# A change to a kernel

A Trainium2 kernel in raw Bass. Each change is traced through the code before it is run; then its result is given, and at the end why.

## The inputs

The reference program's inputs, by name, type and shape:

~~~text
x: float32 [1024, 512]
src: int32 [16384]
dst: int32 [16384]
L0_gnn_Wq: float32 [512, 512]
L0_gnn_bq: float32 [512]
L0_gnn_Wk: float32 [512, 512]
L0_gnn_bk: float32 [512]
L0_gnn_Wv: float32 [512, 512]
L0_gnn_bv: float32 [512]
L0_mix_W_in: float32 [512, 512]
L0_mix_b_in: float32 [512]
L0_mix_W_q: float32 [64, 4]
L0_mix_W_k: float32 [64, 4]
L0_mix_W_v: float32 [64, 64]
L0_mix_W_out: float32 [512, 512]
L0_mix_b_out: float32 [512]
L0_ffn_weight: float32 [512, 512]
L0_ffn_bias: float32 [512]
L1_gnn_Wq: float32 [2, 512, 512]
L1_gnn_bq: float32 [2, 512]
L1_gnn_Wk: float32 [2, 512, 512]
L1_gnn_Wv: float32 [2, 512, 512]
L1_gnn_Wo: float32 [2, 512, 512]
L1_gnn_bo: float32 [2, 512]
L1_gnn_W1: float32 [2, 256, 512]
L1_gnn_b1: float32 [2, 256]
L1_gnn_W2: float32 [2, 512, 256]
L1_gnn_b2: float32 [2, 512]
L1_gnn_g1: float32 [2, 512]
L1_gnn_beta1: float32 [2, 512]
L1_gnn_g2: float32 [2, 512]
L1_gnn_beta2: float32 [2, 512]
L1_gnn_ln_g: float32 [512]
L1_gnn_ln_b: float32 [512]
L1_mix_Wqkv: float32 [512, 1536]
L1_mix_Wout: float32 [512, 512]
L1_mix_bout: float32 [512]
L1_ffn_and_w1: float32 [160, 160]
L1_ffn_and_b1: float32 [160]
L1_ffn_and_w2: float32 [160, 160]
L1_ffn_and_b2: float32 [160]
L1_ffn_or_w1: float32 [160, 160]
L1_ffn_or_b1: float32 [160]
L1_ffn_or_w2: float32 [160, 160]
L1_ffn_or_b2: float32 [160]
L1_ffn_xor_w1: float32 [160, 160]
L1_ffn_xor_b1: float32 [160]
L1_ffn_xor_w2: float32 [160, 160]
L1_ffn_xor_b2: float32 [160]
~~~

## The kernel

This version passes the check below. Parts that the changes do not touch are left out, as marked.

~~~python
import numpy as np
import concourse.bass as bass
from concourse import mybir
from contextlib import ExitStack
N = 1024
D = 512
E = 16384
P = 128
TT = N // P
FC = D // P
EC = E // P
H = 8
DH = D // H
R = 4
L = 2
# ... lines 16 to 19 left out
EPS = 1e-5
NO_EDGE = -1e30
# ... lines 22 to 105 left out
        for step, i in attention_order():
# ... lines 107 to 148 left out
def build(nc, a, out):
# ... lines 150 to 154 left out
    with ctx:
        def sb(name, shape, dt=fp32):
            return ctx.enter_context(nc.sbuf_tensor(name, shape, dt))
        def sem(name):
            return ctx.enter_context(nc.semaphore(name))
        X = sb("X", [P, TT, D])
        xn_at = nc.sbuf_base
        XN = sb("XN", [P, TT, D])
        xt_at = nc.sbuf_base
        XT = sb("XT", [P, FC, N])
# ... lines 165 to 168 left out
        KR = sb("KR", [P, 2, N])
        KS0 = nc.alloc_sbuf_tensor_at("KS0", [P, 2, N], fp32r, offset=ks_at)
        ag_at = nc.sbuf_base
        AG = sb("AG", [P, FC, N])
# ... lines 173 to 178 left out
        SM = sb("SM", [P, 2, N])
# ... lines 180 to 188 left out
        st = sb("st", [P, TT, 6])
        mv = sb("mv", [P, TT, 2])
        rstd = sb("rstd", [P, TT])
# ... lines 192 to 195 left out
        bns = sb("bns", [P, 8])
# ... lines 197 to 199 left out
        ag, kr = flat(AG), flat(KR)
# ... lines 201 to 252 left out
        ucol, wcol, crow = rl[:, 8:12], bns[:, 0:4], bns[:]
# ... lines 254 to 269 left out
        zT = SM[:, 0, :]
        PTr = PT[:, 0:8192].rearrange("p (b e s n) -> p b e s n", b=2, e=2, s=TT)
        SMs = [SM[:, 0, :], SM[:, 1, :], PT[:, 8192:9216], PT[:, 9216:10240]]
        GV = XN
# ... lines 274 to 278 left out
        YS = SM[:].rearrange("p a b -> p (a b)")
# ... lines 280 to 283 left out
        W1r = nc.alloc_sbuf_tensor_at("W1r", [P, 3 * GE], fp32r, offset=qs_at + 4 * 512)
        bits = ag[:, 0:512].rearrange("p (t j n) -> p t j n", t=TT, j=4)
        m16 = ag[:, 512:544].rearrange("p (t j) -> p t j", t=TT)
        i16 = ag[:, 544:560]
        i16m = ag[:, 560:576]
        flags = ag[:, 576:608].rearrange("p (t j) -> p t j", t=TT)
        ysel = ag[:, 608:656].rearrange("p (t r k) -> p t r k", t=TT, r=2)
        pick = ag[:, 656:680].rearrange("p (t k) -> p t k", t=TT)
        res = ag[:, 688:704].rearrange("p (t r) -> p t r", t=TT)
# ... lines 293 to 298 stand in the diff
        w_loaded = [sem(f"w_loaded{s}") for s in range(WSLOTS)]
        row_loaded = [sem(f"row_loaded{s}") for s in range(2)]
        x_loaded = [sem(f"x_loaded{j}") for j in range(4)]
        idx_loaded, cols_loaded, bd_loaded, nib_loaded = (
            sem(n) for n in ("idx_loaded", "cols_loaded", "bd_loaded", "nib_loaded"))
        const_made, bd_cleared, blk_made, i16_made = (
            sem(n) for n in ("const_made", "bd_cleared", "blk_made", "i16_made"))
        pool_link, dve_link = sem("pool_link"), sem("dve_link")
        bounds_made, onehot_ready, onehot_used, mm_bounds = (
            sem(n) for n in ("bounds_made", "onehot_ready", "onehot_used", "minmax_made"))
        sums_made, bnd_made = sem("prefix_sums_made"), sem("bnd_made")
        wqn_loaded, wkn_loaded, bias_rows_loaded, wcol_made, ucol_made = (
            sem(n) for n in ("wqn_loaded", "wkn_loaded", "bias_rows_loaded", "wcol_made", "ucol_made"))
        v_loaded, mixrows_loaded, ones_row_made, x_var, x_std, x_shift_made = (
            sem(n) for n in ("v_loaded", "mixrows_loaded", "ones_row_made", "x_var", "x_std", "x_shift_made"))
        wq_rounded, m_rounded, m0_split, wv_rounded, wv_split, x0_rounded, keys_normed = (
            sem(n) for n in ("wq_rounded", "m_rounded", "m0_split", "wv_rounded", "wv_split", "x0_rounded", "keys_normed"))
        counts_floored, logs_taken, mask_made = sem("counts_floored"), sem("logs_taken"), sem("mask_made")
        negm_made, masked0, probs0 = sem("negm_made"), sem("masked0"), sem("probs0")
        rows_normed, var_ready, std_ready = sem("rows_normed"), sem("var_ready"), sem("std_ready")
        keys_max_ready, keys_exp, queries_shifted, queries_exp, queries_normed = (
            sem(n) for n in ("keys_max_ready", "keys_exp", "queries_shifted", "queries_exp", "queries_normed"))
        x2_var, x2_std, x2_shift_made = (sem(n) for n in ("x2_var", "x2_std", "x2_shift_made"))
        wstat, wsign, wmean, ffn_row = sem("w_sums"), sem("w_signs"), sem("w_mean"), sem("ffn_row_used")
        kneg, kexp, x1_biased = sem("min_ready"), sem("elu_exp"), sem("x1_biased")
        probs, recips, bn_ready, state_ready, act_chunk_ready = (
            sem(n) for n in ("probs", "recips", "bn_ready", "state_ready", "act_chunk_ready"))
        q_rounded, q_split, k_rounded, sel_made = (sem(n) for n in ("q_rounded", "q_split", "k_rounded", "sel_made"))
        v0_rounded, q0_rounded, p0_rounded = (sem(n) for n in ("v0_rounded", "q0_rounded", "p0_rounded"))
        xT_rounded, w_rounded, w_split, x_whole, ffn_made, ffn_added, z_cleared = (
            sem(n) for n in ("xT_rounded", "w_rounded", "w_split", "x_whole", "ffn_made", "ffn_added", "z_cleared"))
# ... lines 330 to 335 stand in the diff
        def evacuated(name, i):
            engine = JOBS[INDEX[(name, i)]][1]
            return {"dve": dve_evacuated, "act": act_evacuated, "dve_xT": xT_evacuated}[engine], EVAC_COUNT[(name, i)]
        def full(eng, name, i):
            eng.wait_ge(psum_full, INDEX[(name, i)] + 1)
            return slot_of(name, i)
        def done(eng, name, i):
            eng.wait_ge(*evacuated(name, i))
# ... lines 344 to 352 left out
        def row_ready(eng, name):
            n = ROWS.index(name)
            eng.wait_ge(row_loaded[n % 2], 16 * (n // 2 + 1))
# ... lines 356 to 367 left out
        for l in range(L):
            LAST_USE.update({f"gv{l}": (f"gv{l}", 3), f"gq{l}": (f"q{l}g", H - 1), f"gk{l}": (f"k{l}g", 3),
                             f"go{l}": (f"wo{l}", 3), f"w12{l}": (f"f{l}", 3)})
        block = ctx.enter_context(nc.Block())
        @block.sync
        def _(sp):
            sp.dma_start(idx_i, a["idx"]).then_inc(idx_loaded, 16)
            def load_row(n):
                sp.dma_start(BC[:, n % 2, :], a["rows"][n:n + 1, :].broadcast_to([P, D])).then_inc(row_loaded[n % 2], 16)
# ... lines 377 to 388 left out
            for j in range(4):
                sp.dma_start(X[:, 2 * j:2 * j + 2, :], x_v[:, 2 * j:2 * j + 2, :]).then_inc(x_loaded[j], 16)
            sp.dma_start(bias_rows, a["brows"].unsqueeze(0).broadcast_to([P, 2, D])).then_inc(bias_rows_loaded, 16)
# ... lines 392 to 403 left out
            sp.wait_ge(psum_full, INDEX[(f"rsum_bc{L - 1}g", H // 2 - 1)] + 1)
# ... lines 405 to 418 left out
            sp.dma_start(b2bc, a["nb2"].broadcast_to([P, 3])).then_inc(nib_loaded, 16)
            sp.wait_ge(stored, 32)
        @block.gpsimd
        def _(pool):
            links = [0]
            def link(ins):
                links[0] += 1
                ins.then_inc(pool_link, 1)
                pool.wait_ge(pool_link, links[0])
# ... lines 428 to 471 left out
            def add_ffn(j):
                xs = X[:, 2 * j:2 * j + 2, :]
                pool.wait_ge(ffn_made, j + 1)
                nc.gpsimd.tensor_tensor(xs, xs, SM[:, j % 2, :].rearrange("p (t d) -> p t d", t=2), ALU.add).then_inc(ffn_added, 1)
            def rest_of_weight(n):
                name = SPLIT_WEIGHTS[n]
                pool.wait_ge(w_rounded, n + 1)
                nc.gpsimd.tensor_tensor(WL[WSLOT[name]][:], wtile(name), ROUNDED[name][:].bitcast(fp32),
                                        ALU.subtract).then_inc(w_split, 1)
# ... lines 481 to 544 left out
        def _(act):
# ... lines 546 to 549 left out
            def take_std(n, c0=0, c1=TT):
                act.wait_ge(var_ready, n)
                nc.scalar.activation(rstd[:, c0:c1], rstd[:, c0:c1], ACT.Sqrt).then_inc(std_ready, 1)
# ... lines 553 to 562 left out
            for at, name in ((0, "mk"), (64, "mq")):
                for e in range(2):
                    dst = bd_flat[e * DH:(e + 1) * DH, at + R * e:at + R * e + 4 * 104].rearrange("p (c x) -> p c x", x=104)[:, :, 0:R]
                    act.dma_start(dst, a[name].unsqueeze(1).broadcast_to([DH, FC, R])).then_inc(bd_loaded, 16)
            for e in range(2):
                act.dma_start(bdv[e * DH:(e + 1) * DH, e * DH:(e + 1) * DH], a["mv"]).then_inc(bd_loaded, 16)
            src = full(act, "wqk", 0)
            nc.scalar.activation(wqkR[:, :, 0:96], src[:, 0:384].rearrange("p (c n) -> p c n", c=FC), ACT.Copy).then_inc(wq_rounded, 1)
            for hf in range(2):
                half = slice(hf * 4, hf * 4 + 4)
                act.wait_ge(x_var, hf + 1)
                nc.scalar.activation(rstd[:, half], rstd[:, half], ACT.Sqrt).then_inc(x_std, 1)
                act.wait_ge(x_shift_made, hf + 1)
                for t in range(hf * 4, hf * 4 + 4):
                    nc.scalar.activation(XN[:, t, :], X[:, t, :], ACT.Identity, bias=xshift[:, t:t + 1],
                                         scale=rstd[:, t:t + 1]).then_inc(rows_normed, 1)
            act.wait_ge(wcol_made, 1)
            nc.scalar.activation(wqkR[:, :, 96], wcol, ACT.Copy).then_inc(wq_rounded, 1)
            for j in range(2):
                src = full(act, "M", j)
                nc.scalar.activation(MR[:, 2 * j:2 * j + 2, :], src.rearrange("p (c n) -> p c n", c=2), ACT.Copy,
                                     scale=float(D) ** -0.5).then_inc(m_rounded, 1)
            for j in range(4):
                src = full(act, "xT0", j).rearrange("p (c n) -> p c n", c=FC)
                nc.scalar.activation(X0R[:, :, 2 * j * P:2 * (j + 1) * P], src, ACT.Copy).then_inc(x0_rounded, 1)
            copy_out(bcol, "b0", 0, lambda s: s[0:97, 0:1])
            act.wait_ge(v_loaded, 16)
            nc.scalar.activation(WVR[:], wv0, ACT.Copy).then_inc(wv_rounded, 1)
            src = full(act, "kq", 0)
            done(act, "b0", 0)
            nc.scalar.activation(kqT, src[0:97, :], ACT.Identity, bias=bcol, scale=1.0).then_inc(act_evacuated, 1)
            act.wait_ge(keys_max_ready, 1)
            nc.scalar.activation(kqT[0:32, :], kqT[0:32, :], ACT.Exp, bias=kmax, scale=1.0, accum_out=ksum).then_inc(keys_exp, 1)
            def round_query(i):
                src = full(act, "q0", i)
                act.wait_ge(ucol_made, 1)
                nc.scalar.activation(Q0R[:, i, :], src, ACT.Identity, bias=ucol[:, i:i + 1],
                                     scale=1.0).then_inc(q0_rounded, 1)
# ... lines 601 to 607 left out
            nc.scalar.activation(kx, src[0:32, 0:D], ACT.Copy, scale=krec).then_inc(act_evacuated, 1)
            copy_out(qsT[0:32, :], "qsT", 0, lambda s: s[0:32, :])
            four32 = lambda s: s[:, 0:128].rearrange("p (c n) -> p c n", c=FC)
            for t in range(TT):
                copy_out(MASK[:, t, :], "counts", t)
                for name, i in BETWEEN[t]:
# ... lines 614 to 619 left out
                    elif name == "v0":
                        src = full(act, "v0", i).rearrange("p (t d) -> p t d", t=2)
                        nc.scalar.activation(V0R[:, 2 * i:2 * i + 2, :], src, ACT.Copy).then_inc(v0_rounded, 1)
# ... lines 623 to 627 left out
            for n in range(TT + LAG0 + 1):
# ... lines 629 to 631 left out
                if n >= 1 and n - 1 < TT:
                    i = n - 1
                    act.wait_ge(masked0, i + 1)
                    nc.scalar.activation(SM[:, i % 2, :], SM[:, i % 2, :], ACT.Exp, bias=nm[:, i:i + 1], scale=-1.0,
                                         accum_out=ls[:, 0, i:i + 1]).then_inc(probs0, 1)
                i = n - LAG0
                if 0 <= i < TT:
# ... lines 639 to 641 left out
                    nc.scalar.activation(P0R[:].rearrange("p s n -> p (s n)"), src, ACT.Copy).then_inc(p0_rounded, 1)
                if n == TT:
                    act.wait_ge(wmean, 1)
                    wf = wtile("ffn")
                    nc.scalar.activation(WL[WSLOT["ffn"]][:], wf, ACT.Sign, bias=tiny[:, 2:3], scale=1.0).then_inc(wsign, 1)
# ... lines 647 to 654 left out
            def normalise_pair(j):
                pair = slice(2 * j, 2 * j + 2)
                act.wait_ge(x2_var, j + 1)
                nc.scalar.activation(rstd[:, pair], rstd[:, pair], ACT.Sqrt).then_inc(x2_std, 1)
                act.wait_ge(x2_shift_made, j + 1)
                for t in (2 * j, 2 * j + 1):
                    nc.scalar.activation(XN[:, t, :], X[:, t, :], ACT.Identity, bias=xshift[:, t:t + 1],
                                         scale=rstd[:, t:t + 1]).then_inc(rows_normed, 1)
            def elu_exp(j):
                act.wait_ge(kneg, j + 1)
                nc.scalar.activation(SM[:, j % 2, :], SM[:, j % 2, :], ACT.Exp).then_inc(kexp, 1)
# ... lines 666 to 682 left out
            for j in range(4):
                act.wait_ge(kneg, j + 5)
                nc.scalar.activation(SM[:, j % 2, :], SM[:, j % 2, :], ACT.Exp).then_inc(kexp, 1)
# ... lines 686 to 688 left out
            for j in range(2):
                src = slot_of("mixM1", j).rearrange("p (t d) -> p t d", t=2)
                nc.scalar.activation(M1R[:, 2 * j:2 * j + 2, :], src, ACT.Copy).then_inc(m1_rounded, 1)
            copy_out(GV[:, 2:4, :], "gv0", 1, lambda s: s.rearrange("p (t d) -> p t d", t=2))
            for j in range(FC):
                done(act, "zb", j)
                nc.scalar.activation(Q1R[:, j, :], QT1[:, j, :], ACT.Copy).then_inc(q1_scaled_rounded, 1)
            copy_out(GV[:, 6:8, :], "gv0", 3, lambda s: s.rearrange("p (t d) -> p t d", t=2))
            for l in range(L):
                for j in (1, 3) if l else ():
                    copy_out(GV[:, 2 * j:2 * j + 2, :], f"gv{l}", j, lambda s: s.rearrange("p (t d) -> p t d", t=2))
                def exp_unit(n):
                    act.wait_ge(*evacuated(f"score{l}g", n))
# ... lines 702 to 704 left out
                    nc.scalar.activation(SMs[n % SMB], SMs[n % SMB], ACT.Exp, bias=nm[:, n % 8:n % 8 + 1], scale=-1.0,
                                         accum_out=ls[:, pair % 2, 2 * t + e:2 * t + e + 1]).then_inc(probs, 1)
# ... lines 707 to 712 left out
                for step, n in attention_order():
                    if step == "q":
# ... lines 715 to 717 left out
                        nc.scalar.activation(QS[:, n % 2, 0, :], QF[:], ACT.Copy).then_inc(q_rounded, 1)
                    elif step == "k":
                        if n >= 2:
                            act.wait_ge(psum_full, INDEX[(f"score{l}g", 16 * n - 17)] + 1)
                        elif n == 1:
                            act.wait_ge(*pt_free)
                        src = full(act, f"k{l}g", n)
                        nc.scalar.activation(KS[n % 2][:, 0, :], src, ACT.Copy).then_inc(k_rounded, 1)
                    elif step == "score" and n >= 1:
                        exp_until(n - 1)
                    elif step == "turn":
                        exp_until(n)
                        if n % 2 == 1:
# ... lines 731 to 749 stand in the diff
                                     scale=sumc[:, 0, t:t + 1]).then_inc(out_summed, 1)
            o_v = out.rearrange("(t p) d -> p t d", p=P)
            act.wait_ge(out_summed, TT)
            act.dma_start(o_v[:, :, 112:D], X[:, :, 112:D]).then_inc(stored, 16)
            copy_out(FT[:, N:2 * N], "fT", 1)
            for i in range(1, 2 * HG, 2):
                src = full(act, "hid", i)
                nc.scalar.activation(HT[0:GU, i // 2, N:2 * N], src[0:GU, :], ACT.Relu).then_inc(act_evacuated, 1)
            copy_out(YS[:, N:2 * N], "y", 1)
            act.wait_ge(nibbles_added, 1)
            act.dma_start(o_v[:, :, 0:112], X[:, :, 0:112]).then_inc(stored, 16)
            act.wait_ge(stored, 32)
        @block.vector
        def _(dve):
            links = [0]
            def link(ins):
                links[0] += 1
                ins.then_inc(dve_link, 1)
                dve.wait_ge(dve_link, links[0])
            rounds = [0]
            def var(n_cols, first=0):
                rounds[0] += 1
                nc.vector.tensor_scalar(rstd[:, first:n_cols], mv[:, first:n_cols, 1], EPS, None, ALU.add).then_inc(var_ready, 1)
            def inverse(n_cols, first=0):
                dve.wait_ge(std_ready, rounds[0])
                link(nc.vector.reciprocal(rstd[:, first:n_cols], rstd[:, first:n_cols]))
            def std(n_cols, first=0):
                var(n_cols, first)
                inverse(n_cols, first)
            def row_stats(t, src):
                link(nc.vector.bn_stats(st[:, t, :], src))
                nc.vector.bn_aggr(mv[:, t, :], st[:, t, :]).then_inc(dve_link, 1)
                links[0] += 1
            def stats_of(sources):
                sums = {}
                for t in range(TT + 1):
                    if t < TT:
                        nc.vector.bn_stats(st[:, t, :], sources(t)).then_inc(dve_link, 1)
                        links[0] += 1
                        sums[t] = links[0]
                    if t >= 1:
                        dve.wait_ge(dve_link, sums[t - 1])
                        nc.vector.bn_aggr(mv[:, t - 1, :], st[:, t - 1, :]).then_inc(dve_link, 1)
                        links[0] += 1
            def normalise(*tiles):
                for t in tiles:
                    nc.vector.tensor_scalar(XN1[:, t, :], X[:, t, :], mv[:, t, 0:1], rstd[:, t:t + 1],
                                            ALU.subtract, ALU.mult).then_inc(rows_normed, 1)
# ... lines 798 to 801 left out
            two = lambda s: s.rearrange("p (t d) -> p t d", t=2)
            def rest_of_xT(n, j):
# ... lines 804 to 806 left out
                nc.vector.tensor_tensor(XTL[:, :, js], src, XTR[:, :, js].bitcast(fp32), ALU.subtract).then_inc(xT_evacuated, 1)
# ... lines 808 to 813 left out
            nc.vector.tensor_reduce(cmin, drow_f, AX.X, ALU.min)
            link(nc.vector.tensor_reduce(cmax, drow_f, AX.X, ALU.max))
            nc.vector.tensor_copy(cm8[:, 0:8], cmin.broadcast_to([P, 8]))
            nc.vector.tensor_copy(cm8[:, 8:16], cmax.broadcast_to([P, 8])).then_inc(mm_bounds, 1)
# ... lines 818 to 821 left out
            dve.wait_ge(*evacuated("bounds", 0))
# ... lines 823 to 833 left out
            dve.wait_ge(*evacuated("before", 0))
# ... lines 835 to 844 left out
            for hf in range(2):
# ... lines 846 to 850 left out
                nc.vector.tensor_scalar(rstd[:, half], mv[:, half, 1], EPS, None, ALU.add).then_inc(x_var, 1)
# ... lines 852 to 856 left out
            nc.vector.tensor_tensor(wqkL[:, :, 0:96], src[:, 0:384].rearrange("p (c n) -> p c n", c=FC),
                                    wqkR[:, :, 0:96].bitcast(fp32), ALU.subtract).then_inc(dve_evacuated, 1)
# ... lines 859 to 867 left out
            nc.vector.tensor_tensor(wqkL[:, :, 96], wcol, wqkR[:, :, 96].bitcast(fp32), ALU.subtract).then_inc(wcol_made, 1)
            for j in range(2):
                src = full(dve, "M", j).rearrange("p (c n) -> p c n", c=2)
                dve.wait_ge(m_rounded, j + 1)
                nc.vector.scalar_tensor_tensor(ML[:, 2 * j:2 * j + 2, :], src, float(D) ** -0.5,
                                               MR[:, 2 * j:2 * j + 2, :].bitcast(fp32), ALU.mult, ALU.subtract).then_inc(dve_evacuated, 1)
            for j in range(4):
# ... lines 875 to 877 left out
                nc.vector.tensor_tensor(X0L[:, :, js], src, X0R[:, :, js].bitcast(fp32), ALU.subtract).then_inc(dve_evacuated, 1)
            def between(name, i):
                if name == "v0":
                    src = two(full(dve, "v0", i))
                    dve.wait_ge(v0_rounded, i + 1)
                    nc.vector.tensor_tensor(V0L[:, 2 * i:2 * i + 2, :], src, V0R[:, 2 * i:2 * i + 2, :].bitcast(fp32),
                                            ALU.subtract).then_inc(dve_evacuated, 1)
                elif name == "q0":
                    src = full(dve, "q0", i)
                    dve.wait_ge(q0_rounded, i + 1)
                    nc.vector.scalar_tensor_tensor(Q0L[:, i, :], src, ucol[:, i:i + 1], Q0R[:, i, :].bitcast(fp32),
                                                   ALU.add, ALU.subtract).then_inc(dve_evacuated, 1)
# ... lines 890 to 893 left out
                elif name == "mixout":
                    src = two(full(dve, "mixout", i))
                    nc.vector.tensor_tensor(X[:, 2 * i:2 * i + 2, :], src, X[:, 2 * i:2 * i + 2, :], ALU.add).then_inc(dve_evacuated, 1)
# ... lines 897 to 904 left out
            nc.vector.tensor_tensor(WVL[:], wv0, WVR[:].bitcast(fp32), ALU.subtract).then_inc(wv_split, 1)
            done(dve, "kq", 0)
            nc.vector.tensor_reduce(kmax, kqT[0:32, :], AX.X, ALU.max, negate=True).then_inc(keys_max_ready, 1)
# ... lines 908 to 913 left out
            nc.vector.tensor_tensor(q4, l4, qm.rearrange("p (t h) -> p t h", t=TT).unsqueeze(3).broadcast_to([P, TT, H, R]),
                                    ALU.subtract).then_inc(queries_shifted, 1)
# ... lines 916 to 944 left out
            for n in range(TT + LAG0 + 1):
                if n == 6:
# ... lines 947 to 949 left out
                    nc.vector.tensor_reduce(tiny[:, 1:2], wfl, AX.X, ALU.add, apply_absolute_value=True).then_inc(wstat, 1)
# ... lines 951 to 954 left out
                if n < TT:
# ... lines 956 to 958 left out
                    else:
                        dve.wait_ge(*evacuated("adjT", 7))
                    nc.vector.scalar_tensor_tensor(SM[:, n % 2, :], src, crow[:, n:n + 1], adj0[:, n, :],
                                                   ALU.add, ALU.mult).then_inc(dve_evacuated, 1)
                    dve.wait_ge(*evacuated("score0", n))
                    dve.wait_ge(negm_made, n + 1)
                    nc.vector.tensor_tensor_reduce(out=SM[:, n % 2, :], in0=SM[:, n % 2, :], in1=negm[:, n % 2, :],
                                                   scale=-1.0, scalar=3e38, op0=ALU.add, op1=ALU.min,
                                                   accum_out=nm[:, n:n + 1]).then_inc(masked0, 1)
                i = n - LAG0
                if 0 <= i < TT:
                    src = full(dve, "turn0", i)
                    dve.wait_ge(p0_rounded, i + 1)
                    nc.vector.tensor_tensor(P0L[:].rearrange("p s n -> p (s n)"), src,
                                            P0R[:].rearrange("p s n -> p (s n)").bitcast(fp32), ALU.subtract).then_inc(dve_evacuated, 1)
# ... lines 974 to 977 left out
                if i >= 0:
# ... lines 979 to 983 left out
                    dve.wait_ge(*evacuated("attn0", i))
                    row_stats(i, X[:, i, :])
                    dve.wait_ge(dve_link, links[0])
# ... lines 987 to 999 left out
            def ffn_stats(j):
# ... lines 1001 to 1004 left out
                dve.wait_ge(dve_link, links[0])
                nc.vector.tensor_scalar(rstd[:, pair], mv[:, pair, 1], EPS, None, ALU.add).then_inc(x2_var, 1)
                dve.wait_ge(x2_std, j + 1)
                link(nc.vector.reciprocal(rstd[:, pair], rstd[:, pair]))
                nc.vector.scalar_tensor_tensor(xshift[:, pair], mv[:, pair, 0], -1.0, rstd[:, pair],
                                               ALU.mult, ALU.mult).then_inc(x2_shift_made, 1)
            def ffn_out(j):
                y = two(SM[:, j % 2, :])
                src = two(full(dve, "ffn", j))
                if j == 0:
                    dve.wait_ge(*evacuated("wsum", 0))
# ... lines 1016 to 1018 left out
                dve.wait_ge(*evacuated("ffn", j))
                link(nc.vector.tensor_scalar(y, y, -1.0, 1.0, ALU.max, ALU.min))
                link(nc.vector.tensor_scalar(y, y, 7.0, MAGIC, ALU.mult, ALU.add))
                nc.vector.tensor_scalar(y, y, MAGIC, 1.0 / 7.0, ALU.subtract, ALU.mult).then_inc(ffn_made, 1)
            def elu1(dst, name, j, n):
                src = full(dve, name, j)
                nc.vector.tensor_scalar(SM[:, n % 2, :], src, 0.0, None, ALU.min).then_inc(kneg, 1)
                dve.wait_ge(kexp, n + 1)
                nc.vector.scalar_tensor_tensor(dst, src, 0.0, SM[:, n % 2, :], ALU.max, ALU.add).then_inc(dve_evacuated, 1)
# ... lines 1028 to 1047 left out
            blk4 = blk.unsqueeze(1).broadcast_to([P, FC, P])
# ... lines 1049 to 1055 left out
            for j in range(2):
                src = two(full(dve, "mixM1", j))
                dve.wait_ge(m1_rounded, j + 1)
                nc.vector.tensor_tensor(M1L[:, 2 * j:2 * j + 2, :], src, M1R[:, 2 * j:2 * j + 2, :].bitcast(fp32),
                                        ALU.subtract).then_inc(dve_evacuated, 1)
# ... lines 1061 to 1064 left out
            copy_out(GV[:, 0:2, :], "gv0", 0, two)
            for j in range(4):
                src = full(dve, "zb", j)
                nc.vector.tensor_tensor(QT1[:, j, :], QT1[:, j, :], src, ALU.mult).then_inc(dve_evacuated, 1)
            for j in range(4):
                dve.wait_ge(q1_scaled_rounded, j + 1)
                nc.vector.tensor_tensor(Q1L[:, j, :], QT1[:, j, :], Q1R[:, j, :].bitcast(fp32), ALU.subtract).then_inc(q1_scaled_split, 1)
            copy_out(GV[:, 4:6, :], "gv0", 2, two)
            dve.wait_ge(x1_biased, TT)
# ... lines 1074 to 1080 stand in the diff
                                                   ALU.add, ALU.add).then_inc(dve_evacuated, 1)
                    done(dve, name, c)
                    nc.vector.bn_stats(st[:, 2 * c, :], XT[:, c, 0:D])
# ... lines 1084 to 1092 stand in the diff
                link(nc.vector.tensor_tensor(shift, mv[:, c0:c1, 0], scale, ALU.mult))
                nc.vector.tensor_tensor(shift, col(be)[:, c0:c1], shift, ALU.subtract).then_inc(bn_ready, 1)
# ... lines 1095 to 1101 stand in the diff
            for l in range(L):
                if l:
                    for j in (0, 2):
                        copy_out(GV[:, 2 * j:2 * j + 2, :], f"gv{l}", j, two)
                for step, n in attention_order():
                    if step == "q":
                        if n or l:
                            dve.wait_ge(q_rounded, H * l + n)
                            dve.wait_ge(q_split, H * l + n)
# ... lines 1111 to 1113 left out
                    elif step == "k":
                        src = full(dve, f"k{l}g", n)
                        dve.wait_ge(k_rounded, H // 2 * l + n + 1)
                        nc.vector.tensor_tensor(KS[n % 2][:, 1, :], src, KS[n % 2][:, 0, :].bitcast(fp32),
                                                ALU.subtract).then_inc(dve_evacuated, 1)
                    elif step == "score":
# ... lines 1120 to 1124 left out
                        nc.vector.tensor_tensor_reduce(out=SMs[n % SMB], in0=src, in1=MASK[:, unit(n)[2], :],
                                                       scale=-1.0, scalar=-0.1 * NO_EDGE, op0=ALU.add, op1=ALU.min,
                                                       accum_out=nm[:, n % 8:n % 8 + 1]).then_inc(dve_evacuated, 1)
                    elif step == "turn":
                        if n % 2 == 0:
                            turned(dve, copy_out, l, n)
                    elif step == "rsum":
# ... lines 1132 to 1137 left out
                        nc.vector.tensor_tensor(rT[32:48, :], src[0:16, 0:P], rT[0:16, :].bitcast(fp32),
                                                ALU.subtract).then_inc(dve_evacuated, 1)
                    elif step == "rsum_bc":
                        done(dve, f"agg{l}g", 4 * n + 3)
                        src = full(dve, f"rsum_bc{l}g", n)
                        nc.vector.tensor_tensor(AG[:, n, :], AG[:, n, :], src, ALU.mult).then_inc(dve_evacuated, 1)
                    if step == "turn" and n % 16 == 15:
                        dve.wait_ge(probs, UNITS * l + n + 1)
                        if n > 16 or l:
# ... lines 1147 to 1170 stand in the diff
                    if t % 2 == 0:
# ... lines 1172 to 1208 stand in the diff
            link(nc.vector.tensor_scalar(b0, m16, 0.0, None, ALU.is_lt))
            nc.vector.scalar_tensor_tensor(F6[:, :, :, 0], m16[:, :, 0:2], 16.0, b0[:, :, 0:2], ALU.add, ALU.mult)
            nc.vector.scalar_tensor_tensor(F6[:, :, :, 1], m16[:, :, 2:4], 16.0, b0[:, :, 2:4], ALU.add, ALU.mult)
            for r in range(2):
                nc.vector.tensor_copy(F6[:, :, r, 2:4], XN[:, :, 2:4])
                last = nc.vector.tensor_copy(F6[:, :, r, 4:5], XN[:, :, 1:2])
            link(last)
            f6 = F6.rearrange("p t r j -> p (t r) j")
            nc.vector.tensor_copy(Fr[:, :, 64:70], f6)
# ... lines 1218 to 1224 stand in the diff
            nc.vector.tensor_tensor(act_on.unsqueeze(2), pick[:, :, 2:3], flags[:, :, 3:4], ALU.max)
            link(nc.vector.tensor_scalar(pick[:, :, 2:3], pick[:, :, 2:3], 0.5, None, ALU.is_lt))
            link(nc.vector.tensor_tensor(act_on.unsqueeze(2), act_on.unsqueeze(2), flags[:, :, 0:1], ALU.mult))
            for i in range(0, 2 * HG, 2):
                src = full(dve, "hid", i)
                nc.vector.tensor_scalar(HT[0:GU, i // 2, 0:N], src[0:GU, :], 0.0, None, ALU.max).then_inc(dve_evacuated, 1)
            copy_out(YS[:, 0:N], "y", 0)
            ykf = yk.rearrange("p t r k -> p (t r) k")
            for j in range(2):
                src = full(dve, "yT", j)
                nc.vector.tensor_reduce(ykf[:, j * TT:(j + 1) * TT, :],
                                        src.rearrange("p (n g k) -> p n k g", n=TT, g=HG)[:, :, 0:3, :],
                                        AX.X, ALU.add).then_inc(dve_evacuated, 1)
            dve.wait_ge(nib_loaded, 16 * NIB_LOADS)
            done(dve, "yT", 1)
            link(nc.vector.tensor_tensor(ykf, ykf, b2bc.unsqueeze(1).broadcast_to([P, 2 * TT, 3]), ALU.add))
# ... lines 1241 to 1244 left out
            link(nc.vector.tensor_reduce(resf, ysel.rearrange("p t r k -> p (t r) k"), AX.X, ALU.add))
            link(nc.vector.tensor_scalar(resf, resf, 0.0, 15.0, ALU.max, ALU.min))
            link(nc.vector.tensor_scalar(resf, resf, MAGIC, MAGIC, ALU.add, ALU.subtract))
            onef = oneh.rearrange("p t r n -> p (t r) n")
            link(nc.vector.tensor_tensor(onef, resf.unsqueeze(2).broadcast_to([P, 2 * TT, 16]),
                                         i16.unsqueeze(1).broadcast_to([P, 2 * TT, 16]), ALU.is_equal))
            onet = oneh.rearrange("p t r n -> p t (r n)")
            link(nc.vector.scalar_tensor_tensor(onet, onet, 2.0, act_on.unsqueeze(2).broadcast_to([P, TT, 32]),
                                                ALU.mult, ALU.mult))
            dve.wait_ge(out_summed, TT)
            nc.vector.tensor_tensor(X[:, :, 80:112], X[:, :, 80:112], onet, ALU.add).then_inc(nibbles_added, 1)
        @block.tensor
        def _(pe):
            waited = {}
            def wait(s, v):
                if waited.get(id(s), 0) < v:
                    pe.wait_ge(s, v)
                    waited[id(s)] = v
            def begin(name, i):
                j = INDEX[(name, i)]
                if j >= 4:
                    wait(*evacuated(*JOBS[j - 4][0]))
                return slot_of(name, i)
            def need(name, *idx):
                for i in idx:
                    wait(*evacuated(name, i))
# ... lines 1271 to 1319 left out
            def split_weight(name):
                wait(w_split, SPLIT_WEIGHTS.index(name) + 1)
# ... lines 1322 to 1338 left out
            def mixer_step(name, i):
# ... lines 1340 to 1372 left out
                elif name == "kq":
                    need("wqk", 0)
                    wait(wcol_made, 2)
# ... lines 1376 to 1469 left out
            for n in range(TT + LAG0 + 1):
# ... lines 1471 to 1483 left out
                if 0 <= i < TT:
                    slot = begin("turn0", i)
                    pe.wait_ge(probs0, i + 1)
                    for s in range(TT):
                        last = turn(slot[:, s * P:(s + 1) * P], SM[:, i % 2, s * P:(s + 1) * P])
# ... lines 1489 to 1497 left out
            for name, j in AFTER_ATTN0:
                if name in ("xT1", "xT2"):
                    xT(int(name[-1]), j)
                elif name == "ffn":
                    wait(wsign, 1)
# ... lines 1503 to 1539 left out
                end(halves(slot, lambda k: selh[:, c, :], lambda k: zT, 1))
            split_token_major("gv0", *split_weight("gv0"), jobs=(2, 3))
            need("mixM1", 0, 1)
            wait(q1_scaled_split, 4)
            for j in range(4):
                slot = begin("mixout1", j)
                for hf in range(2):
                    ts = slice((2 * j + hf) * P, (2 * j + hf + 1) * P)
                    last = parts(slot[:, hf * D:(hf + 1) * D], lambda k: (Q1R[:, k, ts], Q1L[:, k, ts]),
# ... lines 1549 to 1558 stand in the diff
                        head = 2 * (g // 4) + e
                        last = mm(slot[e * DH:(e + 1) * DH, 0:2 * P], GV[:, s, head * DH:(head + 1) * DH],
                                  PTr[:, g % 2, e, s, :], s == 0, s == TT - 1)
                return last
            def both_heads(l, n):
                pair, _, t = unit(n)
                b = n // 8
                wait(q_rounded, H * l + b + 1)
                wait(q_split, H * l + b + 1)
                need(f"k{l}g", pair)
                slots = [slot_of(f"score{l}g", n + e) for e in range(2)]
                for hf in range(2):
                    hs = slice(hf * D, (hf + 1) * D)
                    for i, (qp, kp) in enumerate(((0, 0), (0, 1), (1, 0))):
                        for e in range(2):
                            own = slice(e * DH, (e + 1) * DH)
                            last = mm(slots[e][:, hs], QS[own, b % 2, qp, t % 4 * P:(t % 4 + 1) * P],
                                      KS[pair % 2][own, kp, hs], i == 0, i == 2)
# ... lines 1577 to 1585 left out
            for l in range(L):
                if l:
                    w_ready(pe, f"gv{l}")
                    token_major(f"gv{l}", wtile(f"gv{l}"), XT, ready=lambda k: state(2 * l, k))
                w_ready(pe, f"gq{l}")
                wait(x_whole, 4)
                for step, n in attention_order():
                    slot = begin(f"{step}{l}g", n)
                    if step == "q":
                        pair, hf = n // 2, n % 2
                        w = wtile(f"gq{l}")
                        for k in range(FC):
                            last = mm(slot[:, 0:D], w[:, k, pair * P:(pair + 1) * P], XT[:, k, hf * D:(hf + 1) * D],
                                      k == 0, k == FC - 1)
                        end(last)
                    elif step == "k":
# ... lines 1602 to 1604 left out
                        end(halves(slot, lambda k: w[:, k, n * P:(n + 1) * P], lambda k: XT[:, k, :], FC))
                    elif step == "score":
                        if n % 2 == 1:
                            both_heads(l, n - 1)
                    elif step == "turn":
                        wait(probs, UNITS * l + n + 1)
# ... lines 1611 to 1613 left out
                    elif step == "rsum":
                        wait(recips, H // 2 * l + n + 1)
                        end(turn(slot[0:16, 0:P], rl[:]))
                        if n == H // 2 - 1:
                            w_ready(pe, f"go{l}")
                            wo_slot = begin(f"wo{l}", 0)
                            project(wo_slot, l, (0, 1))
                    elif step == "rsum_bc":
                        need(f"rsum{l}g", n)
                        wait(sel_made, 1)
# ... lines 1624 to 1685 left out
    src, dst = g["src"].reshape(EC, P), g["dst"].reshape(EC, P)
# ... lines 1687 to 1725 left out
~~~

## The check

Each version is built for the chip and then run in the instruction-level simulator with its race detector on. The run must end, and the outputs must be finite and agree with the reference within bounds. A version can fail by a data race, a semaphore race, a deadlock, NaN or inf, wrong values, a read of memory that it has not written, or a refusal by the build. The simulator fills memory that was never written with NaN and refuses most reads of bytes that still belong to an earlier tile.

## Change 1, to the kernel above

~~~diff
--- before.py
+++ after.py
@@ -293,6 +293,8 @@
         act_on = ag[:, 704:712]
         oneh = ag[:, 768:1024].rearrange("p (t r n) -> p t r n", t=TT, r=2)
         sumc = ag[:, 1024:1040].rearrange("p (c t) -> p c t", c=2)
+        ysum, neg_mean, ysq = (ag[:, 1040 + 8 * n:1048 + 8 * n] for n in range(3))
+        squares = ag[:, 3072:3584]
         yk = ag[:, 2048:2096].rearrange("p (t r k) -> p t r k", t=TT, r=2)
         psum_full, dve_evacuated, act_evacuated, xT_evacuated = (
             sem(n) for n in ("psum_full", "dve_evacuated", "act_evacuated", "xT_evacuated"))
@@ -330,6 +332,7 @@
         m1_rounded, q1_scaled_rounded, q1_scaled_split = (
             sem(n) for n in ("m1_rounded", "q1_scaled_rounded", "q1_scaled_split"))
         hid_ready, stored = sem("features_ready"), sem("stored")
+        y_summed, mean_taken, y_squared = sem("y_summed"), sem("mean_taken"), sem("y_squared")
         shift_added, out_summed, nibbles_added, hid_cleared, w1_split, sum_ready = (
             sem(n) for n in ("shift_added", "out_summed", "nibbles_added", "hid_cleared", "w1_split", "sum_coefficients_ready"))
         slot_of = lambda name, i: psum[:, INDEX[(name, i)] % 4, :]
@@ -731,19 +734,30 @@
                             turned(act, copy_out, l, n)
                     elif step == "agg":
                         copy_out(AG[:, n // 4, n % 4 * 256:(n % 4 + 1) * 256], f"agg{l}g", n, lambda s: s[:, 0:256])
-                def bn_third_chunk(n):
-                    take_std(2 * n + 3, 0, FC - 1)
+                def bn_chunk(n, c):
                     act.wait_ge(bn_ready, 2 * n + 1)
-                    nc.scalar.activation(XT[:, 2, :], XT[:, 2, :], ACT.Identity, bias=bns[:, 6:7],
-                                         scale=bns[:, 2:3]).then_inc(act_chunk_ready, 1)
-                    take_std(2 * n + 4, FC - 1, FC)
-                bn_third_chunk(2 * l)
+                    nc.scalar.activation(XT[:, c, :], XT[:, c, :], ACT.Identity, bias=bns[:, 4 + c:5 + c],
+                                         scale=bns[:, c:c + 1]).then_inc(act_chunk_ready, 1)
+                take_std(4 * l + 3, 0, FC - 1)
+                bn_chunk(2 * l, 2)
+                take_std(4 * l + 4, FC - 1, FC)
                 for c in range(2):
                     src = full(act, f"h{l}", c)
                     nc.scalar.activation(KR[:, c, :], src, ACT.Relu, bias=col(f"gb1{l}", c), scale=1.0).then_inc(act_evacuated, 1)
-                bn_third_chunk(2 * l + 1)
-            take_std(3 + 4 * L)
-            take_std(4 + 4 * L)
+                take_std(4 * l + 5, 0, FC - 1)
+                bn_chunk(2 * l + 1, 0)
+                bn_chunk(2 * l + 1, 1)
+                take_std(4 * l + 6, FC - 1, FC)
+                bn_chunk(2 * l + 1, 2)
+            take_std(3 + 4 * L, 0, TT // 2)
+            take_std(4 + 4 * L, TT // 2, TT)
+            for t in range(TT - 1):
+                act.wait_ge(y_summed, t + 1)
+                nc.scalar.activation(neg_mean[:, t:t + 1], ysum[:, t:t + 1], ACT.Copy, scale=-1.0 / D).then_inc(mean_taken, 1)
+                act.wait_ge(mean_taken, t + 1)
+                nc.scalar.activation(squares, X[:, t, :], ACT.Square, bias=neg_mean[:, t:t + 1], scale=1.0,
+                                     accum_out=ysq[:, t:t + 1]).then_inc(y_squared, 1)
+            take_std(5 + 4 * L)
             act.wait_ge(sum_ready, 1)
             for t in range(TT):
                 nc.scalar.activation(X[:, t, :], X[:, t, :], ACT.Identity, bias=sumc[:, 1, t:t + 1],
@@ -1074,7 +1088,7 @@
             for j in range(4):
                 src = two(full(dve, "mixout1", j))
                 nc.vector.tensor_tensor(X[:, 2 * j:2 * j + 2, :], src, X[:, 2 * j:2 * j + 2, :], ALU.add).then_inc(dve_evacuated, 1)
-            def branch_and_norm(name, bias, g, be):
+            def branch_and_norm(name, bias, g, be, own):
                 for c in range(FC):
                     src = full(dve, name, c)
                     nc.vector.scalar_tensor_tensor(XT[:, c, :], src, col(bias, c), XT[:, c, :],
@@ -1084,9 +1098,9 @@
                     link(nc.vector.bn_stats(st[:, 2 * c + 1, :], XT[:, c, D:N]))
                     link(nc.vector.bn_aggr(mv[:, c, :], st[:, 2 * c:2 * c + 2, :]))
                     if c == FC - 2:
-                        batchnorm(g, be, 0, FC - 1)
-                batchnorm(g, be, FC - 1, FC)
-            def batchnorm(g, be, c0, c1):
+                        batchnorm(g, be, 0, FC - 1, own)
+                batchnorm(g, be, FC - 1, FC, own)
+            def batchnorm(g, be, c0, c1, own):
                 std(c1, c0)
                 scale, shift = bns[:, c0:c1], bns[:, FC + c0:FC + c1]
                 link(nc.vector.tensor_tensor(scale, rstd[:, c0:c1], col(g)[:, c0:c1], ALU.mult))
@@ -1095,7 +1109,7 @@
                 bn_rounds[0] += 1
                 dve.wait_ge(bn_ready, bn_rounds[0])
                 for c in range(c0, c1):
-                    if c != FC - 2:
+                    if c in own:
                         nc.vector.tensor_scalar(XT[:, c, :], XT[:, c, :], bns[:, c:c + 1], bns[:, 4 + c:5 + c],
                                                 ALU.mult, ALU.add).then_inc(state_ready, 1)
             bn_rounds = [0]
@@ -1147,24 +1161,32 @@
                             dve.wait_ge(psum_full, INDEX[(f"rsum{l}g", n // 16 - 1) if n > 16 else ("rsum0g", H // 2 - 1)] + 1)
                         link(nc.vector.tensor_scalar(rl[:], ls[:, n // 16 % 2, :], 1e-16, None, ALU.add))
                         nc.vector.reciprocal(rl[:], rl[:]).then_inc(recips, 1)
-                branch_and_norm(f"wo{l}", f"gbo{l}", f"g1{l}", f"be1{l}")
-                dve.wait_ge(act_chunk_ready, 2 * l + 1)
-                branch_and_norm(f"f{l}", f"gb2{l}", f"g2{l}", f"be2{l}")
-            stats_of(lambda t: two(full(dve, "gT", t // 2) if t % 2 == 0 else slot_of("gT", t // 2))[:, t % 2, :])
-            dve.wait_ge(dve_link, links[0])
-            std(TT)
-            row_ready(dve, "L1_gnn_ln_g")
-            dve.wait_ge(shift_added, TT)
+                branch_and_norm(f"wo{l}", f"gbo{l}", f"g1{l}", f"be1{l}", (0, 1, 3))
+                dve.wait_ge(act_chunk_ready, 4 * l + 1)
+                branch_and_norm(f"f{l}", f"gb2{l}", f"g2{l}", f"be2{l}", (3,))
             made = {}
             def step(key, ins):
                 ins.then_inc(dve_link, 1)
                 links[0] += 1
                 made[key] = links[0]
-            for n in range(TT + 3):
+            for t in range(TT + 1):
+                if t < TT:
+                    src = full(dve, "gT", t // 2) if t % 2 == 0 else slot_of("gT", t // 2)
+                    step(("stats", t), nc.vector.bn_stats(st[:, t, :], two(src)[:, t % 2, :]))
+                if t >= 1:
+                    dve.wait_ge(dve_link, made["stats", t - 1])
+                    step(("moments", t - 1), nc.vector.bn_aggr(mv[:, t - 1, :], st[:, t - 1, :]))
+                if t == TT // 2 + 1:
+                    dve.wait_ge(dve_link, made["moments", TT // 2 - 1])
+                    var(TT // 2)
+            dve.wait_ge(dve_link, made["moments", TT - 1])
+            var(TT, TT // 2)
+            row_ready(dve, "L1_gnn_ln_g")
+            for n in range(TT + 1):
                 t = n
                 if t < TT:
                     if t >= 2:
-                        dve.wait_ge(dve_link, made["sum", t - 2])
+                        dve.wait_ge(y_summed, t - 1)
                     src = two(slot_of("gT", t // 2))[:, t % 2, :]
                     ins = nc.vector.scalar_tensor_tensor(SM[:, t % 2, 0:D], src, mv[:, t, 0:1], row("L1_gnn_ln_g"),
                                                          ALU.subtract, ALU.mult)
@@ -1172,37 +1194,42 @@
                         step(("scaled", t), ins)
                     else:
                         ins.then_inc(dve_evacuated, 1)
+                if n == 0:
+                    continue
+                if n == 1:
+                    inverse(TT)
+                    dve.wait_ge(shift_added, TT)
                 t = n - 1
-                if 0 <= t < TT:
-                    if t % 2 == 0:
-                        dve.wait_ge(dve_link, made["scaled", t])
-                    else:
-                        dve.wait_ge(*evacuated("gT", t // 2))
-                    step(("sum", t), nc.vector.scalar_tensor_tensor(X[:, t, :], SM[:, t % 2, 0:D], rstd[:, t:t + 1],
-                                                                     X[:, t, :], ALU.mult, ALU.add))
-                t = n - 2
-                if 0 <= t < TT:
-                    dve.wait_ge(dve_link, made["sum", t])
-                    step(("stats", t), nc.vector.bn_stats(st[:, t, :], X[:, t, :]))
-                t = n - 3
-                if 0 <= t < TT:
-                    dve.wait_ge(dve_link, made["stats", t])
-                    step(("moments", t), nc.vector.bn_aggr(mv[:, t, :], st[:, t, :]))
-            dve.wait_ge(dve_link, links[0])
-            std(TT)
-            for t in range(TT):
-                last = nc.vector.tensor_scalar(XN[:, t, 0:80], X[:, t, 0:80], mv[:, t, 0:1], rstd[:, t:t + 1],
-                                               ALU.subtract, ALU.mult)
-            link(last)
+                if t % 2 == 0:
+                    dve.wait_ge(dve_link, made["scaled", t])
+                else:
+                    dve.wait_ge(*evacuated("gT", t // 2))
+                if t < TT - 1:
+                    nc.vector.scalar_tensor_tensor(X[:, t, :], SM[:, t % 2, 0:D], rstd[:, t:t + 1], X[:, t, :], ALU.mult, ALU.add,
+                                                   accum_out=ysum[:, t:t + 1]).then_inc(y_summed, 1)
+                else:
+                    nc.vector.scalar_tensor_tensor(X[:, t, :], SM[:, t % 2, 0:D], rstd[:, t:t + 1], X[:, t, :],
+                                                   ALU.mult, ALU.add).then_inc(y_summed, 1)
+            dve.wait_ge(y_summed, TT)
+            link(nc.vector.bn_stats(st[:, TT - 1, :], X[:, TT - 1, :]))
+            link(nc.vector.bn_aggr(mv[:, TT - 1, :], st[:, TT - 1, :]))
+            nc.vector.tensor_scalar(neg_mean[:, TT - 1:TT], mv[:, TT - 1, 0:1], -1.0, None, ALU.mult)
+            nc.vector.tensor_scalar(rstd[:, TT - 1:TT], mv[:, TT - 1, 1:2], EPS, None, ALU.add)
+            dve.wait_ge(y_squared, TT - 1)
+            nc.vector.tensor_scalar(rstd[:, 0:TT - 1], ysq[:, 0:TT - 1], 1.0 / D, EPS, ALU.mult, ALU.add).then_inc(var_ready, 1)
+            rounds[0] += 1
+            step("centred", nc.vector.tensor_tensor(XN[:, :, 0:80], X[:, :, 0:80],
+                                                    neg_mean.unsqueeze(2).broadcast_to([P, TT, 80]), ALU.add))
+            inverse(TT)
             nc.vector.tensor_scalar(sumc[:, 0, :], rstd[:], 1.0, None, ALU.add)
-            nc.vector.scalar_tensor_tensor(sumc[:, 1, :], mv[:, :, 0], -1.0, rstd[:], ALU.mult, ALU.mult).then_inc(sum_ready, 1)
+            nc.vector.tensor_tensor(sumc[:, 1, :], neg_mean, rstd[:], ALU.mult).then_inc(sum_ready, 1)
+            link(nc.vector.tensor_tensor(XN[:, :, 0:80], XN[:, :, 0:80],
+                                         rstd[:].unsqueeze(2).broadcast_to([P, TT, 80]), ALU.mult))
             dve.wait_ge(i16_made, 2)
             dve.wait_ge(hid_cleared, 1)
-            nc.vector.tensor_scalar(flags[:, :, 0:1], XN[:, :, 0:1], 0.5, None, ALU.is_ge)
-            nc.vector.tensor_scalar(flags[:, :, 1:4], XN[:, :, 1:4], 0.5, None, ALU.is_gt)
-            link(nc.vector.tensor_scalar(bits, XN[:, :, 16:80].rearrange("p t (j n) -> p t j n", j=4), 0.5, None, ALU.is_gt))
+            link(nc.vector.scalar_tensor_tensor(bits, XN[:, :, 16:80].rearrange("p t (j n) -> p t j n", j=4), 0.5,
+                                                i16m.unsqueeze(1).unsqueeze(1).broadcast_to([P, TT, 4, 16]), ALU.is_gt, ALU.mult))
             bf = bits.rearrange("p t j n -> p (t j) n")
-            link(nc.vector.tensor_tensor(bf, bf, i16m.unsqueeze(1).broadcast_to([P, TT * 4, 16]), ALU.mult))
             mf = m16.rearrange("p t j -> p (t j)")
             link(nc.vector.tensor_reduce(mf, bf, AX.X, ALU.min))
             b0 = bits[:, :, 0, 0:4]
@@ -1218,7 +1245,10 @@
             link(nc.vector.tensor_copy(Fr[:, :, 0:6], f6))
             nc.vector.tensor_tensor(Fr[:, :, 32:38], f6, Fr[:, :, 0:6].bitcast(fp32), ALU.subtract)
             nc.vector.tensor_tensor(Fr[:, :, 96:102], f6, Fr[:, :, 0:6].bitcast(fp32), ALU.subtract).then_inc(hid_ready, 1)
+            nc.vector.tensor_scalar(flags[:, :, 0:1], XN[:, :, 0:1], 0.5, None, ALU.is_ge)
+            nc.vector.tensor_scalar(flags[:, :, 1:4], XN[:, :, 1:4], 0.5, None, ALU.is_gt)
             copy_out(FT[:, 0:N], "fT", 0)
+            dve.wait_ge(*evacuated("fT", 0))
             nc.vector.tensor_copy(pick[:, :, 0:1], flags[:, :, 1:2])
             nc.vector.scalar_tensor_tensor(pick[:, :, 1:2], flags[:, :, 1:2], 0.5, flags[:, :, 2:3], ALU.is_lt, ALU.mult)
             link(nc.vector.tensor_tensor(pick[:, :, 2:3], flags[:, :, 1:2], flags[:, :, 2:3], ALU.max))
@@ -1549,10 +1579,15 @@
                                  lambda k: (M1R[:, k, :], M1L[:, k, :]), FC)
                 end(last)
             def state(n, c):
-                if c == FC - 2:
-                    wait(act_chunk_ready, n)
+                l, after_ffn = (n - 1) // 2, n % 2 == 0
+                if after_ffn and c < FC - 1:
+                    wait(act_chunk_ready, 4 * l + 2 + c)
+                elif after_ffn:
+                    wait(state_ready, 4 * l + 4)
+                elif c == FC - 2:
+                    wait(act_chunk_ready, 4 * l + 1)
                 else:
-                    wait(state_ready, 3 * n - 2 + min(c, 2))
+                    wait(state_ready, 4 * l + 1 + min(c, 2))
             def aggregate(slot, l, g):
                 for s in range(TT):
                     for e in range(2):
~~~

### Trace

1. The diff, hunk by hunk.
 - 293: names `ysum`, `neg_mean`, `ysq` (AG columns 1040–1063) and `squares` (3072–3583).
 - 330: semaphores `y_summed`, `mean_taken`, `y_squared`.
 - 731: ACT normalises chunk 2 after wo, and chunks 0–2 after f. The last statistics use three `take_std` calls, plus a loop of Copy and Square for t = 0..6.
 - 1074–1101: `own` selects the chunks that DVE normalises.
 - 1147: the gT statistics loop issues `var` in two halves, then the scaled/summed loop.
 - 1172: sums carry `accum_out`; tile 7 uses `bn_stats`; XN is made in two whole-tensor operations; `bits` is fused.
 - 1218: `flags` moves later and a wait on `fT` is added.
 - 1549: PE `state` counts change.

2. Does the `var_ready` numbering agree? The old `take_std(2 * n + 3, ...)` with n = 0 shows that two rounds precede. Layer 0 takes 3, 4, 5, 6 and layer 1 takes 7, 8, 9, 10. The halves of gT are 11 and 12, which are `3 + 4 * L` and `4 + 4 * L`. The manual `rounds[0] += 1` makes 13, matched by `take_std(5 + 4 * L)`. Each call adds one `std_ready`, so `inverse(TT)` at n = 1 waits for 12 and the last one waits for 13. The counts agree.

3. Do the chunk counts agree with PE? After wo, DVE does 0, 1, 3 and ACT does 2; after f, DVE does 3 and ACT does 0, 1, 2. Per layer that is 4 `state_ready` and 4 `act_chunk_ready`. For n = 1, chunks 0, 1, 3 wait for 1, 2, 3 and chunk 2 waits for ACT 1. For n = 2, ACT waits are 2, 3, 4 and chunk 3 waits for `state_ready` 4. For n = 4, l = 1, they are 6, 7, 8 and 8. All are right.

4. Can DVE overwrite `bns` or XT under ACT? Before the f branch DVE waits for `act_chunk_ready` 4l + 1. Before wo of layer 1, PE's `state(2 * l, k)` has waited for the f0 chunks, and wo1 follows those matmuls into PSUM, which DVE meets through `full`. While ACT applies chunks 0–2 after f, DVE writes in `bns` and XT only `bns` columns 3 and 7 and XT chunk 3, which are disjoint. There is also no cycle: DVE's second `std` needs only `take_std(4 * l + 6)`, which ACT reaches after chunks needing `bn_ready` 2n + 1, already given.

5. The gT loops. At t = 0 only stats are taken; at t = 1 the moments of 0 follow a wait on `made["stats", 0]`. At t = 5, `var(4)` follows the wait for moments 3, and at the end the wait for moments 7 precedes `var(TT, TT // 2)`. ACT's square root then works on rstd 0:4 while DVE writes 4:8. At n = 0 the loop scales tile 0 and continues; at n = 1 it scales tile 1, inverts, and sums tile 0. At n = 2, `y_summed` 1 frees SM slot 0. At n = 8, tile 7 is summed after the wait on `evacuated("gT", 3)`. The removed wait on `made["sum", t - 2]` is replaced by this `y_summed` wait.

6. ACT's new loop. Trip t waits for `y_summed` t + 1, writes `neg_mean[t]`, and waits for its own `mean_taken` t + 1 before using it as a pointer bias. That self-wait also follows the earlier Square on ACT, a strict FIFO, before `squares` is rewritten. Trips 0..6 give 7 `y_squared`. DVE waits for `y_squared` 7 before reading `ysq[:, 0:7]`, and that also covers the seven means from ACT.

7. Are the operands legal? Copy with a scale and Square with a bias are ordinary ACTIVATE forms on SBUF. `accum_out` on `scalar_tensor_tensor` has op1 = add, so a sum results on either reading of the reduction; the Trainium skill does not say more of that form. The fused `bits` has three free dimensions per operand, as the `q4` subtraction has. What other names lie on AG at 3072 is decided by lines left out.

8. Who writes each byte that "centred" reads? X is covered by `dve.wait_ge(y_summed, TT)`. `neg_mean[:, 0:7]` comes from ACT and is covered by `y_squared`. `neg_mean[:, 7]` comes from DVE: `nc.vector.tensor_scalar(neg_mean[:, TT - 1:TT], mv[:, TT - 1, 0:1], -1.0, None, ALU.mult)`, which carries no increment. The operations after it are the `rstd[:, 7]` write with no increment, `dve.wait_ge(y_squared, TT - 1)`, the `rstd[:, 0:7]` write incrementing `var_ready`, and then "centred" reading all eight columns of `neg_mean`.

9. Does any wait on DVE close that? `y_squared` 7 comes from ACT trips needing only `y_summed` 1..7, all issued before the `neg_mean[7]` write. So ACT can satisfy it whether or not that write has landed. The `var_ready` increment leads to `std_ready`, but that wait is in `inverse(TT)`, after "centred". The last `link` before it belongs to `bn_aggr`, earlier than the write. Nothing orders this read after this write except issue order on one queue.

10. Is issue order enough? The Trainium skill's VectorE page says the DRAIN does not make a same-engine read after write safe, and that a semaphore or one intervening DVE operation removed the stale reads measured. Two operations do intervene, so silicon may well return the right value. But that is a measurement, while the race check asks for order. The passing code puts a self-wait on such dependencies even with an operation between: `stats_of` issues `bn_stats` of t and still waits for `sums[t - 1]` before `bn_aggr` of t - 1. This dependency has no such wait.

11. The remaining reads. `rstd[:, 7]` goes to ACT under the later `var_ready` increment from the same in-order engine. The XN multiplication follows the link of the reciprocal, whose value counts the "centred" increment too. `sumc[:, 1, :]` follows that link as well, so its `neg_mean` read is ordered. `flags` is read by `pick` after the new wait on `evacuated("fT", 0)`, an increment issued by DVE after the flags. Its closing wait marks the contrast with `neg_mean[7]`.

12. Weighing. Counts, slots and chunk ownership hold. The one open dependency is `neg_mean[:, 7]` from DVE to "centred". It is there on every schedule and needs only the detector to treat same-engine accesses without a semaphore as unordered, which the kernel's own self-waits suggest. The value would probably be right, so the expected failure is a reported data race; the doubt is whether two intervening DVE operations satisfy the detector.

Verdict before the run: it fails with a data race (chance of passing: 30 in 100).

### Result

The version was refused by the build.

~~~text
AssertionError: scalar_tensor_tensor: in1 lowers to [[4096, 128], [0, 8], [0, 4], [1, 16]], which has 3 free dimensions of more than one element; the compiler back end takes at most two besides the partition dimension (contiguous dimensions merge: slice or rearrange the operand so that they do, or issue one scalar_tensor_tensor per outer index) (the compiler back end: "ScalarTensorTensor instruction requires 2D or 3D inputs")
  line 1758, in kernel: build(nc, aps, out)
  line 776, in build: @block.vector
  line 1230, in _: link(nc.vector.scalar_tensor_tensor(bits, XN[:, :, 16:80].rearrange("p t (j n) -> p t j n", j=4), 0.5,
~~~

## Trying a fix

The build refuses line 1230, the fused `bits` operation. Its in1, `i16m.unsqueeze(1).unsqueeze(1).broadcast_to([P, TT, 4, 16])`, lowers to `[[4096, 128], [0, 8], [0, 4], [1, 16]]`: 128 partitions, then t, j and n. That is three free dimensions above one element, where `scalar_tensor_tensor` takes two. Lines 776 and 1758 only enclose the call. Step 7 compares it with the `q4` subtraction, which is a `tensor_tensor`. The change set this off by fusing the comparison with a product that formerly ran on `bf` with t and j merged. A repair that keeps the fusion must give every operand at most two free dimensions. One instruction per j does so with four instructions, against eight per t. The change's other printed `scalar_tensor_tensor` operands have at most two.

~~~diff
--- before.py
+++ after.py
@@ -1228,6 +1228,8 @@
             dve.wait_ge(i16_made, 2)
             dve.wait_ge(hid_cleared, 1)
-            link(nc.vector.scalar_tensor_tensor(bits, XN[:, :, 16:80].rearrange("p t (j n) -> p t j n", j=4), 0.5,
-                                                i16m.unsqueeze(1).unsqueeze(1).broadcast_to([P, TT, 4, 16]), ALU.is_gt, ALU.mult))
+            for j in range(4):
+                last = nc.vector.scalar_tensor_tensor(bits[:, :, j, :], XN[:, :, 16 + 16 * j:32 + 16 * j], 0.5,
+                                                      i16m.unsqueeze(1).broadcast_to([P, TT, 16]), ALU.is_gt, ALU.mult)
+            link(last)
             bf = bits.rearrange("p t j n -> p (t j) n")
             mf = m16.rearrange("p t j -> p (t j)")
~~~

Each of the four operations has free dimensions of 8 and 16 in all operands, so this refusal goes. They write disjoint columns of `bits`, and the link on the last covers the earlier ones of the same in-order engine before the reduction. The refusal came before any simulation, so the unguarded read of `neg_mean[:, 7]` by "centred", found in steps 8 and 9, has not been tested. It likely shows as a data race and weighs most. Chance of passing: 27 in 100.

The patched version failed with a data race.

~~~text
RaceCondition: Single-core race (core 0)
READ(AG) without proper synchronization with prior op WRITE(AG) which is DVE instruction #1095, but this READ is only synchronized with DVE instructions through #1094.
Prior Instruction I-3807 : DVE TensorScalarPtr wait:S[dve_link]>=187 out=[dt.float32@AG_set+1055:[[4096, 128], [1, 1]]] in=[dt.float32@mv_set+14:[[16, 128], [1, 1]], -1] op0=AluOpType.mult reverse0=False op1=AluOpType.bypass reverse1=False apply_transpose=False is_tensor_scalar_addr=False is_scalar_tensor_tensor=False is_tensor_tensor_scan=False negate_second_output=False 
Current Instruction I-3811 : DVE TensorTensor out=[dt.float32@XN_set:[[4096, 128], [512, 8], [1, 80]]] in=[dt.float32@X_set:[[4096, 128], [512, 8], [1, 80]], dt.float32@AG_set+1048:[[4096, 128], [1, 8], [0, 80]]] op=AluOpType.add  update:S[dve_link]++1
~~~

### A second try, on top of the first

The first fault is gone: the version now builds, and a second one shows that the refusal hid. The prior write goes to AG column 1055, which is 1048 + 7, so `neg_mean[:, 7]`. The current read is "centred", with eight columns from 1048. The message gives the write as DVE instruction #1095 and the read's synchronisation as reaching #1094 only, as steps 8 and 9 argue. The write has no increment, and `y_squared` never depended on it; the change brought it in. A repair needs an increment at or after the write and a DVE wait on it before "centred", or an explicit drain on DVE between the two. Linking the following `rstd[:, 7]` write does this: its wait covers the in-order operation before it, and gives the next `rstd` writes a settled start. Linking the `neg_mean` line would serve the race equally.

~~~diff
--- before.py
+++ after.py
@@ -1215,5 +1215,5 @@
             link(nc.vector.bn_aggr(mv[:, TT - 1, :], st[:, TT - 1, :]))
             nc.vector.tensor_scalar(neg_mean[:, TT - 1:TT], mv[:, TT - 1, 0:1], -1.0, None, ALU.mult)
-            nc.vector.tensor_scalar(rstd[:, TT - 1:TT], mv[:, TT - 1, 1:2], EPS, None, ALU.add)
+            link(nc.vector.tensor_scalar(rstd[:, TT - 1:TT], mv[:, TT - 1, 1:2], EPS, None, ALU.add))
             dve.wait_ge(y_squared, TT - 1)
             nc.vector.tensor_scalar(rstd[:, 0:TT - 1], ysq[:, 0:TT - 1], 1.0 / D, EPS, ALU.mult, ALU.add).then_inc(var_ready, 1)
~~~

The link raises `dve_link` by one through the shared `links[0]`, so later waits keep their count, and no other engine is needed for it: no deadlock. "centred" is then synchronised past #1095. What remains are places that only left-out lines decide: what else lies on `squares`, and whether a buffer written after `hid_ready` shares XN with the later `flags` reads. The detector stopped before those, so some doubt stays, but the printed orders hold. Chance of passing: 73 in 100.

The patched version passed the check.

The pass confirms both repairs together: `bits` builds from four slices, and "centred" is ordered after `neg_mean[:, 7]`; the patched version was not run on a chip. "The detector stopped before those" is false for the writes of `squares`: "centred" stands behind the wait for `y_squared` 7, so the first run had made all seven of them; only later uses of those bytes were still to come. The patch gives up one `bits` instruction for four, and the link could wait later, just before "centred". The last forecast's remark on sharing XN guessed at left-out lines.

## Why change 1 failed

The message gives the deciding rule: `scalar_tensor_tensor` takes at most two free dimensions besides the partition dimension, once contiguous ones merge; the zero steps of t and j stayed apart. Before the change the comparison had no in1, and the product was a `tensor_tensor` on t and j already merged. The second rule is the race check's: a DVE read needs a wait that covers the DVE write it reads, or an explicit drain between them, whatever compute operations stand between.

On a chip. The build refuses this version, so no program exists and nothing reaches a chip.

The trace in hindsight. Step 7 went wrong: "The fused `bits` has three free dimensions per operand, as the `q4` subtraction has." It found the number that decides the case and excused it by analogy. The `q4` subtraction is a `tensor_tensor`, and its broadcast `qm` operand is (t h) with a repeated R, which merges to 64 × 4 if `qm` is contiguous. "Per operand" is false as well: `bits` merges to one dimension and the XN slice to two; only in1 keeps three.

Steps 8 to 10 named a race on `neg_mean[:, TT - 1:TT]`, and the first try's run reported it once the build went through. That settles the doubt of step 12: two intervening DVE operations do not satisfy the detector. Step 12 ranked this report first, though a build refusal comes before any run.

To carry over. When a change fuses two vector operations into one `scalar_tensor_tensor`, write out each operand's [step, count] list after merging, broadcasts included, and check that at most two free dimensions remain. A four-axis view of a broadcast need not merge as a contiguous tile does: here two neighbouring zero steps counted as two dimensions.
